# A change to a kernel

A Trainium2 kernel in raw Bass. Each change is traced through the code before it is run; then its result is given, and at the end why.

## The inputs

The reference program's inputs, by name, type and shape:

~~~text
x: float32 [8, 32, 512]
ctx_4096: float32 [8, 512, 512]
L0_xattn_W_lin1: float32 [64, 256]
L0_xattn_b_lin1: float32 [64]
L0_xattn_W_lin2: float32 [64, 256]
L0_xattn_b_lin2: float32 [64]
L0_xattn_W_conv1: float32 [32, 64]
L0_xattn_W_conv2: float32 [64, 64]
L0_xattn_W_conv3: float32 [32, 128]
L0_attn_bv_q: float32 [4, 128]
L0_attn_bv_k: float32 [4, 128]
L0_attn_bv_v: float32 [4, 128]
L0_ffn_w12: float32 [1024, 512]
L0_ffn_b12: float32 [1024]
L0_ffn_w3: float32 [512, 512]
L0_ffn_b3: float32 [512]
~~~

## The kernel

This version passes the check below. Parts that the changes do not touch are left out, as marked.

~~~python
from contextlib import ExitStack
from math import log, sqrt
import numpy as np
import concourse.bass as bass
from concourse import mybir
from concourse.alu_op_type import AluOpType as ALU
ACT = mybir.ActivationFunctionType
AX = mybir.AxisListType
F32 = mybir.dt.float32
F16 = mybir.dt.float16
BF16 = mybir.dt.bfloat16
I32 = mybir.dt.int32
B, C, N = 8, 32, 512
BH = 4
HALVES = B // BH
# ... lines 16 to 35 left out
def constants():
# ... lines 37 to 48 left out
    for _ in range(3):
        part = short(rest)
        rest = np.where(edge == far, 0.0, rest - part.astype(np.float64))
        parts.append(part)
# ... lines 53 to 69 left out
def build(nc, d):
    ctx = ExitStack()
    with ctx:
# ... lines 73 to 88 left out
        w3bd = sb("w3bd", [128, 4, 128], F32)
# ... lines 90 to 95 left out
        X = sb("X", [128, HALVES, N], F32)
# ... lines 97 to 127 left out
        for width in (CMP * N, CMP * N, CMP * 128, CMP * 128):
            operands.append(arena[:, at_:at_ + width])
# ... lines 130 to 141 left out
        for _ in range(2):
            khi.append(take(BH * HEADS * SW, F16).rearrange("p (b c) -> p b c", b=BH))
            klo.append(take(BH * HEADS * SW, F16).rearrange("p (b c) -> p b c", b=BH))
            Sx.append(take(BH * SW).rearrange("p (b s) -> p b s", b=BH))
            Frep.append(take(BH * NPAD).rearrange("p (b n) -> p b n", b=BH))
# ... lines 147 to 160 left out
        chunks = ys[:, 0, 0:128].bitcast(BF16).rearrange("p (c j) -> p c j", c=4)
        chunks_h = ys[0:64, 0, 128:192].bitcast(BF16).rearrange("p (c j) -> p c j", c=4)
        split_rows = ex[0:2 * B * NT, :, :].rearrange("p a b -> p (a b)")[:, 0:256].rearrange("p (a n) -> p a n", a=2)
        s_hi = sb("s_hi", [128, SW], F16)
        s_lo = sb("s_lo", [128, SW], F16)
        own = sb("own", [128, 2, 2 * B * NT], F32)
        take = carver(arena, 0)
        w12T = take(4 * 1024).rearrange("p (k m) -> p k m", k=4)
        w3T = take(4 * 512).rearrange("p (k m) -> p k m", k=4)
        bind, sgb = (take(3 * N).rearrange("p (a n) -> p a n", a=3) for _ in range(2))
        b12 = sb("b12", [128, 8], F32)
        F2 = take(2 * N).rearrange("p (a n) -> p a n", a=2)
        tmp = take(2 * N).rearrange("p (a n) -> p a n", a=2)
        b3row, causal = take(N), take(128)
        qkv = take(3 * N).rearrange("p (a n) -> p a n", a=3)
        qkT = take(8 * 128).rearrange("p (a n) -> p a n", a=8)
        sg = take(4 * 128).rearrange("p (a n) -> p a n", a=4)
        sgm = take(4 * 128).rearrange("p (a n) -> p a n", a=4)
        xn = take(2 * N).rearrange("p (a n) -> p a n", a=2)
        xnT = take(4 * 256).rearrange("p (a n) -> p a n", a=4)
        gate = take(4 * 256).rearrange("p (a n) -> p a n", a=4)
        x4T = take(4 * 256).rearrange("p (a n) -> p a n", a=4)
        outb = take(2 * N).rearrange("p (a n) -> p a n", a=2)
        res = take(2 * N).rearrange("p (a n) -> p a n", a=2)
        alpha = sb("alpha", [128, 12], F32)
        def spread(v, n):
# ... lines 187 to 193 stand in the diff
            "f0_ready f1_ready f2_ready fT_psum fT_hi fT_lo onehot sorted_psum sorted_sb sorted_low key_hi key_lo "
            "cen_done z_psum z_ready vT_psum vT_hi vT_lo "
            "x_main edge_done x_ready sc_ready mx_done d_ready e_ready sum_done r_ready a_ready aT_psum aT_sb "
            "v_psum v_sb y_psum ys_done ymax_done "
            "var_ready std_ready "
            "h3_psum x_updated att_in att_T att_Tc att_sc att_sg att_m att_o ffn_x ffn_T ffn_Tc "
            "ffn_h ffn_g ffn_x4 ffn_o out_ready").split()}
        block = ctx.enter_context(nc.Block())
        def chain(eng, name):
            count = [0]
            def link(ins):
                count[0] += 1
                ins.then_inc(S[name], 1)
                eng.wait_ge(S[name], count[0])
            return link
        PEEL = 6
        def pipeline(eng, p, step, lag, inserts):
            def insert(t):
                for work in inserts.get(t, ()):
                    work()
            for t in range(PEEL):
                step(p, t, (p + t) % 2)
                insert(t)
            end = STEPS - 1
            busy = [i for i in range(PEEL // 2, end // 2) if 2 * i in inserts or 2 * i + 1 in inserts]
            lo = PEEL // 2
            for pair in busy + [end // 2]:
                if lo < pair:
                    with eng.Fori(lo, pair) as i:
                        step(p, 2 * i, p % 2)
                        step(p, 2 * i + 1, 1 - p % 2)
                if pair < end // 2:
                    for t in (2 * pair, 2 * pair + 1):
                        step(p, t, (p + t) % 2)
                        insert(t)
                lo = pair + 1
            for t in range(end, STEPS + (lag if p == len(PASSES) - 1 else 0)):
                step(p, t, (p + t) % 2)
        def behind(stage, p, t, k):
            if not isinstance(t, int) or 0 <= t < STEPS:
                stage(p, t, k)
            elif t < 0 < p:
                stage(p - 1, STEPS + t, k)
        def features_ready(eng, u, l):
            eng.wait_ge(S["f0_ready" if l == 0 else "f1_ready"], 1 if l == 0 else u + 1)
        def freed(eng, s, name, lag=2):
            if not isinstance(s, int) or s >= lag:
                eng.wait_ge(S[name], s + 1 - lag)
        def past(eng, q, name, each=1):
            if q >= 2:
                eng.wait_ge(S[name], each * STEPS * (q - 1))
        OWN_AT = 10
        PASSES = [(u, l) for l in range(2) for u in range(HALVES)]
        Z_BEFORE = [0, 1, 2, 4, 6]
        ROOT_AT, FINISH_AT = 4, 5
# ... lines 249 to 255 stand in the diff
            return (ymax[:, 0:1], ymax[:, 1:2], ymax[:, 2:4], ymax[:, 0:2])[p]
        def spare_work(p, first, values, prepare, after, behind_by=0):
            plan = {t: list(work) for t, work in first.items()}
            if PASSES[p][1] == 0:
                for c in range(VC):
                    plan.setdefault(c + behind_by, []).append(lambda c=c: values(p, c))
            if p + 1 < len(PASSES):
                for j in range(PREP):
# ... lines 264 to 270 stand in the diff
            return bass.AP(v.tensor, v.offset, [v.ap[0]] + step_list)
        def by_head(v):
            return v.rearrange("p (b s h) -> p b h s", b=BH, h=HEADS)
        def heads(v):
            return v.rearrange("p (b h) -> p b h", b=BH)
        def spread(v, n):
            return bass.AP(v.tensor, v.offset, list(v.ap) + [[0, n]])
        def four(v):
            return v.rearrange("p (a n) -> p a n", a=4)
        SORT_BANK = (6, 7)
        VAL_BANK, Y_BANK = 4, 5
        @block.sync
        def _(sp):
            ctx4 = d["ctx_4096"]
            for c in range(3):
                sp.dma_start(crd[8 * c:8 * c + 8, :], ctx4[:, c, :]).then_inc(S["coords"], 16)
            sp.dma_start(to_points, d["c_to_points"]).then_inc(S["first_consts"], 16)
            for b in range(B):
                sp.dma_start(xyz[16 * b:16 * b + 16, :, :], ctx4[b, 0:3, :].rearrange("c (p j) -> p c j", j=32))\
                    .then_inc(S["points_in"], 16)
            sp.dma_start(npoint[:, :], d["c_n"]).then_inc(S["first_consts"], 16)
            for u in range(HALVES):
                sp.dma_start(X[:, u, :], d["x"][BH * u:BH * u + BH].rearrange("b c n -> (b c) n"))\
                    .then_inc(S["x_in"], 16)
            for dst, name in ((ident, "c_ident"), (headmask, "c_headmask"), (iota, "c_iota")):
                sp.dma_start(dst[:, :], d[name]).then_inc(S["consts"], 16)
# ... lines 297 to 349 left out
                key_rows_of(j)
            for p, (u, l) in enumerate(PASSES):
                F = features(u, l)
                features_ready(sp, u, l)
                sp.wait_ge(S["zeroed"], 5)
                past(sp, p, "x_ready")
                for m in range(M):
                    for b in range(BH):
                        sp.dma_start(Frep[p % 2][C * m:C * m + C, b, 0:N], F[C * b:C * b + C, :])\
                            .then_inc(S[f"frep{p % 2}"], 16)
            sp.wait_ge(S["v_psum"], STEPS * 3)
            sp.wait_ge(S["x_ready"], STEPS * 3)
            for i, name in enumerate(("bv_q", "bv_k", "bv_v")):
                row = d[name].rearrange("h e -> (h e)")
                sp.dma_start(bind[:, i, :], bass.AP(row.tensor, row.offset, [[0, 128], [1, N]]))\
                    .then_inc(S["bind_in"], 16)
            b3 = d["b3"]
            sp.dma_start(b3row, bass.AP(b3.tensor, b3.offset, [[0, 128], [1, N]])).then_inc(S["bind_in"], 16)
            sp.dma_start(causal, d["c_causal"]).then_inc(S["bind_in"], 16)
            sp.dma_start(w12T, d["w12T"].rearrange("(k p) m -> p k m", p=128)).then_inc(S["ffn_w"], 16)
            sp.dma_start(w3T, d["w3T"].rearrange("(k p) m -> p k m", p=128)).then_inc(S["ffn_w"], 16)
            for u in range(HALVES):
                sp.wait_ge(S["out_ready"], u + 1)
                sp.dma_start(d["out"][BH * u:BH * u + BH].rearrange("b c n -> (b c) n"), outb[:, u, :])\
                    .then_inc(S["stored"], 16)
            sp.wait_ge(S["stored"], 16 * HALVES)
# ... lines 376 to 385 stand in the diff
                for dst, src in ((w3bd[o, 0, o], d["w3cT"][0:C, :]), (w3bd[o, 1, o], d["w3cT"][C:2 * C, :]),
                                 (w3bd[r:r + 64, 2 + b // 2, o], d["w3cT"][2 * C:4 * C, :])):
                    pool.dma_start(dst, src).then_inc(S["weights"], 16)
            pool.dma_start(b12[:, :], d["b12"]).then_inc(S["weights"], 16)
            g.memset(z[:, :, :, N:NPAD], 0.0).then_inc(S["zeroed"], 1)
            pool.wait_ge(S["own_ready"], 1)
            def lower_differences(j):
                i, slot, half = j - BH, j % 4, j % 2
                pool.wait_ge(S[f"rows_in{slot}"], 16 * (i // 4) + 16)
                freed(pool, i, "dve_counted")
                for nt in range(NT):
                    g.tensor_scalar(low_dif[:, 4 * half + nt, :], key_rows[:, slot, 1, :], -1.0,
                                    own[:, 1, NT * j + nt:NT * j + nt + 1], ALU.mult, ALU.add)\
                        .then_inc(S["low_ready"], 1)
            for j in range(BH, 2 * B):
                lower_differences(j)
            pool.wait_ge(S["ranked"], 1)
            for k in range(2):
                g.memset(Sx[k][:, :, 0:LEFT], 0.0)
                g.memset(Sx[k][:, :, LEFT + N + 4:SW], 0.0).then_inc(S["zeroed"], 1)
                g.memset(Frep[k][:, :, N:NPAD], 0.0).then_inc(S["zeroed"], 1)
            def form_x(p, t, k):
                s = STEPS * p + t
                sx, fr = Sx[p % 2], Frep[p % 2]
                freed(pool, s, "sc_ready")
                if isinstance(t, int) and t == 0:
                    pool.wait_ge(S[f"frep{p % 2}"], 16 * 16 * (p // 2 + 1))
                    pool.wait_ge(S["sorted_sb"], 3 * BH * (p + 1))
                src = window(sx[:, 0, :], G * t, [[SW, BH], [1, G], [1, K]])
                cen = window(fr[:, 0, :], G * t, [[NPAD, BH], [1, G], [0, K]])
                out = xq[:, k, :].rearrange("p (b n i) -> p b n i", b=BH, n=G)
                ins = g.tensor_tensor(out, src, cen, ALU.subtract)
                if isinstance(t, int) and t == 0:
                    ins.then_inc(S["x_main"], 1)
                    pool.wait_ge(S["x_main"], p + 1)
                    for n in range(LEFT):
                        w = LEFT - n
                        ins = g.tensor_tensor(out[:, :, n, 0:w], window(sx[:, 0, :], n + K, [[SW, BH], [0, w]]),
                                              window(fr[:, 0, :], n, [[NPAD, BH], [0, w]]), ALU.subtract)
                        if n < LEFT - 1:
                            ins.then_inc(S["edge_done"], 1)
                    pool.wait_ge(S["edge_done"], (LEFT - 1) * (p + 1))
                ins.then_inc(S["x_ready"], 1)
            def normalise(p, t, k):
                s = STEPS * p + t
                pool.wait_ge(S["r_ready"], s + 1)
                freed(pool, s, "aT_psum")
                g.tensor_tensor(by_head(at[0:ROWS, k, :]), by_head(ex[0:ROWS, k, :]),
                                spread(heads(rs[0:ROWS, k, :]), SPAN), ALU.mult).then_inc(S["a_ready"], 1)
            def step(p, t, k):
                if isinstance(t, int) and t + 1 >= STEPS:
                    if t + 1 == STEPS and p + 1 < len(PASSES):
                        form_x(p + 1, 0, 1 - k)
# ... lines 439 to 447 stand in the diff
            roots = [0]
            def root(n):
                roots[0] += 1
                act.wait_ge(S["var_ready"], roots[0])
                nc.scalar.activation(rstd[:, 0:n], mv[:, 0:n, 1], ACT.Sqrt, bias=eps_col[:, 0:1])\
                    .then_inc(S["std_ready"], 1)
            act.wait_ge(S["dve_link"], 3)
            act.wait_ge(S["consts"], 16 * 3)
            nc.scalar.copy(ident16[:, :], ident[:, :]).then_inc(S["ident16_ready"], 1)
            def prepare(q, j):
                u, l = PASSES[q]
                par = q % 2
                def sorted_out(b):
                    act.wait_ge(S["sorted_psum"], NT * (BH * q + b + 1))
                    if b == 0:
                        act.wait_ge(S["zeroed"], 5)
                        past(act, q, "x_ready")
                        past(act, q, "v_psum")
                    n = 3 * (BH * q + b)
                    nc.scalar.copy(Sx[par][:, b, LEFT:LEFT + N], bank[SORT_BANK[b % 2]][:, :]).then_inc(S["sorted_sb"], 1)
                    act.wait_ge(S["sorted_sb"], n + 1)
                    nc.scalar.copy(Sx[par][:, b, LEFT + N:LEFT + N + 4],
                                   window(Sx[par][:, b, :], LEFT + N - 1, [[0, 4]])).then_inc(S["sorted_sb"], 1)
                    act.wait_ge(S["sorted_sb"], n + 2)
                    if q or b:
# ... lines 473 to 494 left out
                elif j == 1:
                    act.wait_ge(S["fT_psum"], q + 1)
                    if q:
                        act.wait_ge(S["sorted_psum"], NT * BH * q)
                    nc.scalar.copy(fT[:, 0, :], bank[6][:, :]).then_inc(S["fT_hi"], 1)
                elif j == 3:
                    z_out(0)
                elif j == 6 and l == 1:
                    z_out(1)
                for b in range(BH):
                    at_ = j - 7 - NT * b
                    if at_ in (3, 4) and (q or b < 2):
                        keys_low(b, 2 * (at_ - 3))
                for b in range(BH):
                    at_ = j - 7 - NT * b
                    if at_ == 0:
                        sorted_out(b)
                    elif at_ in (1, 2):
                        by_heads(khi, Sx[par][:, b, :], b, 2 * (at_ - 1), "key_hi")
            def value_columns(p, c):
                act.wait_ge(S["vT_psum"], VC * p + c + 1)
                if p:
                    act.wait_ge(S["v_psum"], STEPS * p)
                nc.scalar.copy(vT[:, 0, VCW * c:VCW * c + VCW], bank[6 + c % 2][:, 0:VCW]).then_inc(S["vT_hi"], 1)
            def gates(u):
                for m in range(4):
                    act.wait_ge(S["ffn_h"], 4 * u + m + 1)
# ... lines 522 to 540 stand in the diff
                O = OUTS[l]
                act.wait_ge(S["folded"], 2 * l + 1)
                link(nc.scalar.activation(wfull[l], bank[0][:, 0:O], ACT.Copy, scale=W_SCALE))
                link(nc.scalar.copy(wv_hi[l][:, :], wfull[l]))
                nc.scalar.copy(wback[l], wv_hi[l][:, :]).then_inc(S["fold_taken"], 1)
                act.wait_ge(S["folded"], 2 * l + 2)
                for b in range(BH):
                    r = slice(C * b, C * b + C)
                    nc.scalar.copy(wcen[l][r, O * b:O * b + O], bank[1][r, 0:O])
                    nc.scalar.mul(wdif[l][r, O * b:O * b + O], bank[1][r, 64:64 + O], -1.0)
                nc.scalar.copy(bias[l][:, :], bank[1][:, 128:129]).then_inc(S["fold_taken"], 1)
                if l == 0:
                    root(2)
            for j in range(4):
                prepare(0, j)
            def count(j, i4):
                act.wait_ge(S["cmp_ready"], j + 1)
                for nt in range(NT):
                    ins = nc.scalar.activation(bank[i4 + nt][:, :], bank[i4 + nt][:, :], ACT.Sign,
                                               accum_out=counts[:, bass.ds(NT * j + nt, 1)])
                ins.then_inc(S["act_counted"], 1)
            with act.Fori(0, CMP // 2) as i:
                count(2 * i, 0)
                count(2 * i + 1, 4)
            for j in range(4, PREP):
                prepare(0, j)
# ... lines 567 to 572 left out
            def factors(p, t, k):
                s, O = STEPS * p + t, OUTS[PASSES[p][1]]
# ... lines 575 to 580 left out
            def step(p, t, k):
                behind(exponentials, p, t, k)
                behind(factors, p, t - 2, k)
            for p in range(len(PASSES)):
                first = {ROOT_AT: [lambda p=p: root(PASSES[p - 1][1] + 1)]} if p else {}
                pipeline(act, p, step, 2, spare_work(p, first, value_columns, prepare, after))
            root(2)
            for j in range(AFTER):
                after(1, j)
            gates(1)
        @block.tensor
        def _(pe):
            def cols(v, start, n):
                return v[:, bass.ds(start, n)]
            def prepare(q, j):
                u, l = PASSES[q]
# ... lines 597 to 625 left out
                elif j in (1, 2):
                    pe.wait_ge(S["cen_done"], 2 * q + 2)
                    centre(0, j - 1)
                elif j in (4, 5) and l == 1:
# ... lines 630 to 646 left out
                        ins = nc.tensor.matmul(bank[6 + c % 2][C * b:C * b + C, 0:VCW], w[0][:, :],
                                               keys[p % 2][:, b, VCW * c:VCW * c + VCW], start=(i == 0), stop=(i == 2))
                ins.then_inc(S["vT_psum"], 1)
            def ffn_hidden(u, m):
                for branch in range(2):
                    for c in range(4):
                        col = 128 * (m + 4 * branch)
                        ins = nc.tensor.matmul(bank[m][:, 128 * branch:128 * branch + 128], w12T[:, c, col:col + 128],
                                               xnT[:, c, 128 * u:128 * u + 128], start=(c == 0), stop=(c == 3))
                ins.then_inc(S["ffn_h"], 1)
            def ffn_out(u, m):
                pe.wait_ge(S["ffn_x4"], 4 * u + m + 1)
                ins = nc.tensor.matmul(bank[4 + u][:, :], x4T[:, m, 128 * u:128 * u + 128], w3T[:, m, :],
                                       start=(m == 0), stop=(m == 3))
                if m == 3:
                    ins.then_inc(S["ffn_o"], 1)
            def after(u, j):
                if j == 0:
                    if u == 0:
                        pe.wait_ge(S["weights"], 16 * (3 * BH + 1))
                        pe.wait_ge(S["sorted_sb"], 3 * BH * len(PASSES))
                    else:
                        pe.wait_ge(S["ffn_Tc"], 1)
                    parts = (FX[:, u, :], F1[:, u, :], F2[:, 0, :], F2[:, 1, :])
                    for i, f in enumerate(parts):
                        if i >= 2:
# ... lines 673 to 686 stand in the diff
                                               start=True, stop=True)
                    ins.then_inc(S["att_sc"], 1)
# ... lines 689 to 695 stand in the diff
                                               qkv[:, 2, 128 * h:128 * h + 128], start=True, stop=True)
                    ins.then_inc(S["att_o"], 1)
# ... lines 698 to 704 stand in the diff
                                                  ident[:, :])
                    ins.then_inc(S["ffn_T"], 1)
            pe.wait_ge(S["first_consts"], 32)
            pe.wait_ge(S["scales_ready"], 1)
            for c in range(3):
                ins = nc.tensor.matmul(bank[7][:, 2 * c:2 * c + 2], to_points[:, 128 * c:128 * c + 128], cs[:, 0:5:4],
                                       start=True, stop=True)
            ins.then_inc(S["scales_psum"], 1)
            pe.wait_ge(S["fold_in"], 16 * 6)
            for l in range(2):
                O = OUTS[l]
                if l:
                    pe.wait_ge(S["fold_taken"], 2)
                for m in range(M):
                    slot = PERMS[l].index(m)
                    ins = nc.tensor.matmul(bank[0][C * m:C * m + C, 0:O], wlin[l][:, 4 * C + slot:8 * C:4],
                                           wconvT[l][:, 0:O], start=True, stop=True)
                ins.then_inc(S["folded"], 1)
                for b in range(BH):
                    for kind in range(2):
                        for slot in range(M):
                            nc.tensor.matmul(bank[1][C * b:C * b + C, 64 * kind:64 * kind + O],
                                             wlin[l][:, 4 * C * kind + slot:4 * C * (kind + 1):4],
                                             wconvT[l][:, 0:O], start=(slot == 0), stop=(slot == M - 1))
                nc.tensor.matmul(bank[1][:, 128:129], wconvT[l], blin[l][:, :], start=True, stop=True)\
                    .then_inc(S["folded"], 1)
# ... lines 731 to 790 left out
            def values(p, t, k):
                l, par = PASSES[p][1], p % 2
# ... lines 793 to 808 left out
            def products(p, t, k):
                l = PASSES[p][1]
# ... lines 811 to 820 left out
            def step(p, t, k):
# ... lines 822 to 826 left out
            for p in range(len(PASSES)):
                pipeline(pe, p, step, 3, spare_work(p, {}, value_columns, prepare, after))
            pe.wait_ge(S["ffn_w"], 32)
            pe.wait_ge(S["d_ready"], STEPS * len(PASSES))
            pe.wait_ge(S["aT_sb"], STEPS * len(PASSES))
            ffn_hidden(0, 0)
            ffn_hidden(0, 1)
            after(1, 0)
            ffn_hidden(0, 2)
            ffn_hidden(0, 3)
            pe.wait_ge(S["ymax_done"], STEPS * len(PASSES))
            for j in range(1, AFTER):
                after(1, j)
# ... lines 840 to 847 left out
        def _(dve):
            v = nc.vector
            link = chain(dve, "dve_link")
# ... lines 851 to 863 left out
            v.tensor_reduce(c1(0), crd, AX.X, ALU.min)
            link(v.tensor_reduce(c1(1), crd, AX.X, ALU.max))
            link(v.tensor_tensor(c1(2), c1(1), c1(0), ALU.subtract))
            link(v.tensor_scalar(c1(2), c1(2), 1e-6, None, ALU.add))
            top = float(2 ** BITS - 1)
            v.tensor_scalar(c1(9), c1(2), 4097.0, None, ALU.mult)
            link(v.reciprocal(c1(3), c1(2)))
            v.tensor_tensor(c1(10), c1(9), c1(2), ALU.subtract)
            link(v.tensor_scalar(c1(4), c1(3), top, None, ALU.mult))
            v.tensor_tensor(c1(5), c1(9), c1(10), ALU.subtract)
            link(v.tensor_scalar(c1(13), c1(4), 4097.0, None, ALU.mult))
            v.tensor_tensor(c1(6), c1(2), c1(5), ALU.subtract)
            link(v.tensor_tensor(c1(14), c1(13), c1(4), ALU.subtract))
            link(v.tensor_tensor(c1(7), c1(13), c1(14), ALU.subtract))
            v.tensor_tensor(c1(8), c1(4), c1(7), ALU.subtract)
            link(v.tensor_tensor(c1(11), c1(5), c1(7), ALU.mult))
            link(v.tensor_scalar(c1(11), c1(11), -1.0, top, ALU.mult, ALU.add))
            for x, y, to in ((5, 8, 12), (6, 7, 13), (6, 8, 14)):
                ins = v.tensor_tensor(c1(to), c1(x), c1(y), ALU.mult)
            link(ins)
            for to in (12, 13, 14):
                link(v.tensor_tensor(c1(11), c1(11), c1(to), ALU.subtract))
            link(v.tensor_tensor(c1(12), c1(11), c1(3), ALU.mult))
            v.tensor_tensor(c1(4), c1(4), c1(12), ALU.add).then_inc(S["scales_ready"], 1)
# ... lines 888 to 890 left out
            for c in range(3):
                ins = v.tensor_scalar(xyz[:, c, :], xyz[:, c, :], scales[:, 2 * c:2 * c + 1],
                                      scales[:, 2 * c + 1:2 * c + 2], ALU.subtract, ALU.mult)
# ... lines 894 to 897 left out
            link(v.tensor_tensor(xyz_r, xyz_r, xyz_up, ALU.subtract))
# ... lines 899 to 917 left out
            def cut(w, out, name, rows=128):
# ... lines 919 to 926 left out
                for j in range(4):
                    ins = v.tensor_scalar(out[:, j, :], T[:, j, :], float(2 ** (8 * j + 8)), None, ALU.mult)
# ... lines 929 to 932 left out
            for u in range(HALVES):
                link(v.bn_stats(bst[:, u, 0, :], X[:, u, :]))
# ... lines 935 to 937 left out
            for u in range(HALVES):
                ins = v.tensor_scalar(FX[:, u, :], X[:, u, :], mv[:, u, 0:1], rstd[:, u:u + 1], ALU.subtract, ALU.mult)
            ins.then_inc(S["f0_ready"], 1)
            for l in range(2):
                dve.wait_ge(S["fold_taken"], 2 * l + 1)
                v.tensor_tensor(wv_lo[l][:, :], wfull[l], wback[l], ALU.subtract).then_inc(S["folded_low"], 1)
            def fT_low(q):
                v.tensor_tensor(fT[:, 1, :], bank[6][:, :], fT[:, 0, :], ALU.subtract).then_inc(S["fT_lo"], 1)
# ... lines 946 to 974 left out
            v.tensor_scalar(split[:, 0, :], T3[:, 0, :], float(2 ** 15), None, ALU.mult)
# ... lines 976 to 981 left out
            for j in range(BH, 2 * B):
                i, slot, half = j - BH, j % 4, j % 2
                dve.wait_ge(S[f"rows_in{slot}"], 16 * (i // 4) + 16)
                for nt in range(NT):
                    dve.wait_ge(S["low_ready"], NT * i + nt + 1)
                    c, r = NT * j + nt, 2 * B * NT + NT * j + nt
                    ins = v.scalar_tensor_tensor(low_dif[:, 4 * half + nt, :], key_rows[:, slot, 0, :],
                                                 own[:, 0, c:c + 1], low_dif[:, 4 * half + nt, :],
                                                 ALU.subtract, ALU.is_lt, accum_out=ranks[:, r:r + 1])
# ... lines 991 to 993 left out
            v.tensor_scalar(ranks[:, 0:CMP * NT], counts[:, :], -0.5, 0.5 * (N - 1), ALU.mult, ALU.add)\
                .then_inc(S["ranked"], 1)
            dve.wait_ge(S["ranked"], 1)
            def prepare(q, j):
                u, l = PASSES[q]
# ... lines 999 to 1011 left out
                for b in range(BH):
                    at_ = j - 8 - NT * b
                    if at_ == 0:
# ... lines 1015 to 1017 left out
                        v.tensor_tensor(s_lo[:, :], Sx[par][:, b, :], s_hi[:, :], ALU.subtract)\
                            .then_inc(S["sorted_low"], 1)
                    elif at_ == 1 and q == 0 and b >= 2:
                        dve.wait_ge(S["sorted_low"], b + 1)
                        for h in range(HEADS):
                            ins = v.tensor_scalar(klo[par][:, b, h::HEADS], s_lo[:, :], headmask[:, h:h + 1], None,
                                                  ALU.mult)
                        ins.then_inc(S["key_lo"], 1)
            def value_columns(p, c):
                w = slice(VCW * c, VCW * c + VCW)
                dve.wait_ge(S["vT_hi"], VC * p + c + 1)
                v.tensor_tensor(vT[:, 1, w], bank[6 + c % 2][:, 0:VCW], vT[:, 0, w], ALU.subtract)\
                    .then_inc(S["vT_lo"], 1)
            def finish(p):
                u, l = PASSES[p]
                inverse_root(l + 1)
                for g in range(l + 1):
                    y = ymax_of(p)[:, g, 0:N]
                    link(v.tensor_scalar(y, y, mv[:, g, 0:1], rstd[:, g:g + 1],
                                         ALU.subtract, ALU.mult))
                    dst = F1[:, u, :] if l == 0 else F2[:, g, :]
                    v.scalar_tensor_tensor(dst, y, 0.2, y, ALU.mult, ALU.max)\
                        .then_inc(S["f1_ready" if l == 0 else "f2_ready"], 1)
            def stats(src):
                link(v.bn_stats(lst[:, :], src))
                to_root(v.bn_aggr(mv[:, 0, :], lst[:, :]))
            def gated(u):
                w = slice(128 * u, 128 * u + 128)
                for m in range(4):
                    dve.wait_ge(S["ffn_g"], 4 * u + m + 1)
                    v.scalar_tensor_tensor(x4T[:, m, w], bank[m][:, 128:256], b12[:, 4 + m:5 + m], gate[:, m, w],
                                           ALU.add, ALU.mult).then_inc(S["ffn_x4"], 1)
            def ffn_store(u):
                dve.wait_ge(S["ffn_o"], u + 1)
# ... lines 1052 to 1093 stand in the diff
                    v.tensor_tensor(res[:, u, :], x, b3row, ALU.add).then_inc(S["x_updated"], 1)
                    if u == 1:
                        dve.wait_ge(S["x_updated"], 2)
                        ffn_store(0)
            for j in range(PREP):
                prepare(0, j)
            def softmax_in(p, t, k):
                s = STEPS * p + t
                sc = by_head(bank[k][0:ROWS, 0:BH * COLS])
                dve.wait_ge(S["sc_ready"], s + 1)
                v.tensor_reduce(heads(mx[0:ROWS, k, :]), sc, AX.X, ALU.max).then_inc(S["mx_done"], 1)
                dve.wait_ge(S["mx_done"], s + 1)
                freed(dve, s, "e_ready")
                v.tensor_tensor(by_head(dif[0:ROWS, k, :]), sc,
                                spread(heads(mx[0:ROWS, k, :]), SPAN), ALU.subtract).then_inc(S["d_ready"], 1)
            def softmax_sum(p, t, k):
                s = STEPS * p + t
                dve.wait_ge(S["e_ready"], s + 1)
                v.tensor_reduce(heads(sm[0:ROWS, k, :]), by_head(ex[0:ROWS, k, :]),
                                AX.X, ALU.add).then_inc(S["sum_done"], 1)
                dve.wait_ge(S["sum_done"], s + 1)
                freed(dve, s, "a_ready")
                v.reciprocal(rs[0:ROWS, k, :], sm[0:ROWS, k, :]).then_inc(S["r_ready"], 1)
            def outputs(p, t, k):
                l, par = PASSES[p][1], p % 2
                s, w = STEPS * p + t, ROWS * (l + 1)
                dve.wait_ge(S["y_psum"], s + 1)
                if isinstance(t, int) and t == 0:
                    dve.wait_ge(S["z_ready"], Z_BEFORE[p + 1])
                freed(dve, s, "ymax_done")
                def by_point(a):
                    return a.rearrange("p (g n i) -> p g n i", g=l + 1, n=G)
                v.tensor_tensor(by_point(ys[:, k, 0:w]), by_point(bank[Y_BANK][:, 0:w]),
                                window(z[:, par, 0, :], G * t, [[NPAD, l + 1], [1, G], [0, K]]), ALU.add)\
                    .then_inc(S["ys_done"], 1)
                dve.wait_ge(S["ys_done"], s + 1)
                real = LAST_ROWS if isinstance(t, int) and t == STEPS - 1 else ROWS
                for g in range(l + 1):
                    v.bn_stats(bst[:, g, bass.ds(t, 1), :], ys[:, k, ROWS * g:ROWS * g + real])
                v.tensor_reduce(ymax_of(p)[:, :, bass.ds(G * t, G)], by_point(ys[:, k, 0:w]),
                                AX.X, ALU.max).then_inc(S["ymax_done"], 1)
            def variance(p):
                dve.wait_ge(S["ymax_done"], STEPS * (p + 1))
                for g in range(PASSES[p][1] + 1):
                    ins = v.bn_aggr(mv[:, g, :], bst[:, g, :, :].rearrange("p a b -> p (a b)"))
                to_root(ins)
                dve.wait_ge(S["var_ready"], variances[0])
            def step(p, t, k):
# ... lines 1142 to 1149 stand in the diff
            for j in range(AFTER):
                after(1, j)
            gated(1)
            ffn_store(1)
def kernel(**inputs):
    import concourse.bacc as bacc
    from concourse.bass_utils import run_bass_kernel_spmd
    pre = "L0_"
    arrays = {
        "x": inputs["x"], "ctx_4096": inputs["ctx_4096"],
        "wl0": inputs[pre + "xattn_W_lin1"], "wl1": inputs[pre + "xattn_W_lin2"],
        "bl0": inputs[pre + "xattn_b_lin1"], "bl1": inputs[pre + "xattn_b_lin2"],
        "wc0T": np.transpose(inputs[pre + "xattn_W_conv1"]), "wc1T": np.transpose(inputs[pre + "xattn_W_conv2"]),
        "w3cT": np.transpose(inputs[pre + "xattn_W_conv3"]),
        "bv_q": inputs[pre + "attn_bv_q"], "bv_k": inputs[pre + "attn_bv_k"], "bv_v": inputs[pre + "attn_bv_v"],
        "w12T": np.transpose(inputs[pre + "ffn_w12"]), "b12": np.transpose(np.reshape(inputs[pre + "ffn_b12"], (8, 128))),
        "w3T": np.transpose(inputs[pre + "ffn_w3"]), "b3": inputs[pre + "ffn_b3"],
        **constants(),
    }
    arrays = {f"in_{k}": np.ascontiguousarray(v) for k, v in arrays.items()}
    nc = bacc.Bacc("TRN2", target_bir_lowering=False, num_devices=1)
    d = {k[3:]: nc.dram_tensor(k, a.shape, mybir.dt.from_np(a.dtype), kind="ExternalInput").ap()
         for k, a in arrays.items()}
    d["out"] = nc.dram_tensor("out", (B, C, N), F32, kind="ExternalOutput").ap()
    build(nc, d)
    result = run_bass_kernel_spmd(nc, [arrays], core_ids=[0])
    return result.results[0]["out"]
~~~

## The check

Each version is built for the chip and then run in the instruction-level simulator with its race detector on. The run must end, and the outputs must be finite and agree with the reference within bounds. A version can fail by a data race, a semaphore race, a deadlock, NaN or inf, wrong values, a read of memory that it has not written, or a refusal by the build. The simulator fills memory that was never written with NaN and refuses most reads of bytes that still belong to an earlier tile.

## Change 1, to the kernel above

~~~diff
--- before.py
+++ after.py
@@ -187,7 +187,7 @@
             return bass.AP(v.tensor, v.offset, list(v.ap) + [[0, n]])
         S = {name: sem(name) for name in (
             "coords x_in consts masks fold_in key_rows_in weights first_consts points_in chunk_out chunk_in split_out split_in rows_in0 rows_in1 rows_in2 rows_in3 "
-            "bind_in ffn_w frep0 frep1 stored "
+            "bind_in ffn_w alpha_ready bound frep0 frep1 stored "
             "scales_ready scales_psum chunks_done chunks_h_done chunk_h_in split_done own_psum own_ready cmp_ready act_counted low_ready dve_counted ranked "
             "folded fold_taken folded_low zeroed ident16_ready "
             "dve_link act_link pool_link "
@@ -249,7 +249,7 @@
         VC = 5
         VCW = VW // VC
         PREP = 24
-        AFTER = 10
+        AFTER = 16
         def features(u, l):
             return FX[:, u, :] if l == 0 else F1[:, u, :]
         def ymax_of(p):
@@ -264,7 +264,7 @@
                     plan.setdefault(7 + j, []).append(lambda j=j: prepare(p + 1, j))
             else:
                 for j in range(AFTER):
-                    plan.setdefault(7 + 2 * j, []).append(lambda j=j: after(0, j))
+                    plan.setdefault(11 + 2 * j, []).append(lambda j=j: after(0, j))
             return plan
         def window(base, n0, step_list):
             v = base[:, bass.ds(n0, 1)]
@@ -376,10 +376,10 @@
         @block.gpsimd
         def _(pool):
             g = nc.gpsimd
+            link = chain(pool, "pool_link")
             for dst, name in ((rows_ind, "c_rows"), (inner_mask, "c_inner"), (edge_mask, "c_edge")):
                 pool.dma_start(dst[:, :], d[name]).then_inc(S["masks"], 16)
-            g.memset(w3bd[:, :, :], 0.0).then_inc(S["pool_link"], 1)
-            pool.wait_ge(S["pool_link"], 1)
+            link(g.memset(w3bd[:, :, :], 0.0))
             for b in range(BH):
                 o = slice(C * b, C * b + C)
                 r = 64 * (b % 2)
@@ -439,9 +439,27 @@
                 else:
                     form_x(p, t + 1, 1 - k)
                 behind(normalise, p, t - 1, 1 - k)
+            def binding(a, i):
+                wb, sgn = (x[:, a, :].rearrange("p (h e) -> p h e", h=4) for x in (bind, sgb))
+                if i == 0:
+                    pool.wait_ge(S["alpha_ready"], a + 1)
+                    link(g.tensor_scalar(sgn, wb, 0.0, 2.0, ALU.is_ge, ALU.mult))
+                elif i == 1:
+                    link(g.tensor_scalar(sgn, sgn, -1.0, None, ALU.add))
+                elif i == 2:
+                    link(g.tensor_tensor(sgn, sgn, spread(alpha[:, 4 * a:4 * a + 4], 128), ALU.mult))
+                elif i == 3:
+                    link(g.tensor_tensor(sgn, sgn, wb, ALU.subtract))
+                else:
+                    g.tensor_tensor(wb, sgn, wb, ALU.add).then_inc(S["bound"], 1)
             form_x(0, 0, 0)
             for p in range(len(PASSES)):
-                pipeline(pool, p, step, 1, {})
+                spare = {}
+                if p == len(PASSES) - 1:
+                    for a in range(3):
+                        for i in range(5):
+                            spare[6 + 5 * a + i] = [lambda a=a, i=i: binding(a, i)]
+                pipeline(pool, p, step, 1, spare)
         @block.scalar
         def _(act):
             link = chain(act, "act_link")
@@ -522,19 +540,19 @@
                     nc.scalar.activation(gate[:, m, 128 * u:128 * u + 128], bank[m][:, 0:128], ACT.Silu,
                                          bias=b12[:, m:m + 1]).then_inc(S["ffn_g"], 1)
             def after(u, j):
-                if j in (1, 2, 7):
+                if j in (1, 3, 12):
                     root(1)
-                    if u == 1 and j == 2:
+                    if u == 1 and j == 3:
                         gates(0)
-                elif j == 4:
+                elif j == 7:
                     for a in range(2):
                         act.wait_ge(S["att_T"], 2 * u + a + 1)
                         nc.scalar.copy(qkT[:, 4 * a:4 * a + 4, :], four(bank[6 + a][:, :])).then_inc(S["att_Tc"], 1)
-                elif j == 5:
+                elif j == 9:
                     act.wait_ge(S["att_sc"], u + 1)
                     nc.scalar.activation(sg[:, :, :], four(bank[6][:, :]), ACT.Sigmoid, scale=4.0 * 128 ** -0.5)\
                         .then_inc(S["att_sg"], 1)
-                elif j == 9:
+                elif j == 15:
                     act.wait_ge(S["ffn_T"], u + 1)
                     nc.scalar.copy(xnT[:, :, 128 * u:128 * u + 128], four(bank[6][:, :])).then_inc(S["ffn_Tc"], 1)
             for l in range(2):
@@ -673,14 +691,14 @@
                             pe.wait_ge(S["f2_ready"], 2 * u + i - 1)
                         ins = nc.tensor.matmul(bank[6][:, :], w3bd[:, i, :], f, start=(i == 0), stop=(i == 3))
                     ins.then_inc(S["h3_psum"], 1)
-                elif j == 3:
-                    pe.wait_ge(S["att_in"], u + 1)
+                elif j == 6:
+                    pe.wait_ge(S["att_in"], 2 * u + 1)
                     for a in range(2):
                         for h in range(4):
                             ins = nc.tensor.transpose(bank[6 + a][:, 128 * h:128 * h + 128],
                                                       qkv[:, a, 128 * h:128 * h + 128], ident[:, :])
                         ins.then_inc(S["att_T"], 1)
-                elif j == 4:
+                elif j == 8:
                     pe.wait_ge(S["att_Tc"], 2 * u + 2)
                     for h in range(4):
                         ins = nc.tensor.matmul(bank[6][:, 128 * h:128 * h + 128], qkT[:, 4 + h, :], qkT[:, h, :],
@@ -689,7 +707,8 @@
                     if u == 1:
                         ffn_out(0, 0)
                         ffn_out(0, 1)
-                elif j == 6:
+                elif j == 11:
+                    pe.wait_ge(S["att_in"], 2 * u + 2)
                     pe.wait_ge(S["att_m"], u + 1)
                     for h in range(4):
                         ins = nc.tensor.matmul(bank[7][:, 128 * h:128 * h + 128], sgm[:, h, :],
@@ -698,7 +717,7 @@
                     if u == 1:
                         ffn_out(0, 2)
                         ffn_out(0, 3)
-                elif j == 8:
+                elif j == 14:
                     pe.wait_ge(S["ffn_x"], u + 1)
                     for c in range(4):
                         ins = nc.tensor.transpose(bank[6][:, 128 * c:128 * c + 128], xn[:, u, 128 * c:128 * c + 128],
@@ -1052,42 +1071,35 @@
                 v.tensor_tensor(outb[:, u, :], bank[4 + u][:, :], res[:, u, :], ALU.add).then_inc(S["out_ready"], 1)
             def after(u, j):
                 x = X[:, u, :]
-                if j == 0 and u == 0:
-                    dve.wait_ge(S["bind_in"], 16 * 5)
-                    wb, sgn = (a.rearrange("p a (h e) -> p (a h) e", h=4) for a in (bind, sgb))
-                    link(v.tensor_reduce(alpha[:, :], wb, AX.X, ALU.add, apply_absolute_value=True))
-                    link(v.tensor_scalar(alpha[:, :], alpha[:, :], 1.0 / 128, None, ALU.mult))
-                    link(v.tensor_scalar(sgn, wb, 0.0, 2.0, ALU.is_ge, ALU.mult))
-                    link(v.tensor_scalar(sgn, sgn, -1.0, None, ALU.add))
-                    link(v.tensor_tensor(sgn, sgn, spread(alpha[:, :], 128), ALU.mult))
-                    link(v.tensor_tensor(sgn, sgn, wb, ALU.subtract))
-                    link(v.tensor_tensor(wb, sgn, wb, ALU.add))
-                elif j == 1:
+                if j == 1:
                     dve.wait_ge(S["h3_psum"], u + 1)
                     stats(bank[6][:, :])
                 elif j == 2:
                     inverse_root(1)
                     link(v.tensor_scalar(tmp[:, 0, :], bank[6][:, :], mv[:, 0, 0:1], rstd[:, 0:1], ALU.subtract, ALU.mult))
                     link(v.scalar_tensor_tensor(tmp[:, 1, :], tmp[:, 0, :], 0.2, tmp[:, 0, :], ALU.mult, ALU.max))
+                elif j == 3:
                     link(v.tensor_tensor(x, x, tmp[:, 1, :], ALU.add))
                     stats(x)
-                elif j == 3:
+                elif j == 4:
                     inverse_root(1)
                     link(v.tensor_scalar(xn[:, u, :], x, mv[:, 0, 0:1], rstd[:, 0:1], ALU.subtract, ALU.mult))
-                    for a in range(3):
+                elif j in (5, 6):
+                    dve.wait_ge(S["bound"], 2 + j - 5)
+                    for a in ((0, 1), (2,))[j - 5]:
                         ins = v.tensor_tensor(qkv[:, a, :], xn[:, u, :], bind[:, a, :], ALU.mult)
                     ins.then_inc(S["att_in"], 1)
-                    if u == 1:
+                    if u == 1 and j == 6:
                         gated(0)
-                elif j == 5:
+                elif j == 10:
                     dve.wait_ge(S["att_sg"], u + 1)
                     v.tensor_tensor(sgm[:, :, :], sg[:, :, :], window(causal, 0, [[0, 4], [1, 128]]), ALU.mult)\
                         .then_inc(S["att_m"], 1)
-                elif j == 7:
+                elif j == 12:
                     dve.wait_ge(S["att_o"], u + 1)
                     link(v.tensor_tensor(x, bank[7][:, :], x, ALU.add))
                     stats(x)
-                elif j == 8:
+                elif j == 13:
                     inverse_root(1)
                     v.tensor_scalar(xn[:, u, :], x, mv[:, 0, 0:1], rstd[:, 0:1], ALU.subtract, ALU.mult)\
                         .then_inc(S["ffn_x"], 1)
@@ -1142,8 +1154,18 @@
                 behind(outputs, p, t - 4, k)
                 behind(softmax_sum, p, t - 1, 1 - k)
                 behind(softmax_in, p, t, k)
+            def binding_scales(a):
+                if a == 0:
+                    dve.wait_ge(S["bind_in"], 16 * 5)
+                al = alpha[:, 4 * a:4 * a + 4]
+                link(v.tensor_reduce(al, bind[:, a, :].rearrange("p (h e) -> p h e", h=4), AX.X, ALU.add,
+                                     apply_absolute_value=True))
+                v.tensor_scalar(al, al, 1.0 / 128, None, ALU.mult).then_inc(S["alpha_ready"], 1)
             for p in range(len(PASSES)):
                 first = {3: [lambda p=p: variance(p - 1)], FINISH_AT: [lambda p=p: finish(p - 1)]} if p else {}
+                if p == len(PASSES) - 1:
+                    for a in range(3):
+                        first[6 + a] = [lambda a=a: binding_scales(a)]
                 pipeline(dve, p, step, 4, spare_work(p, first, value_columns, prepare, after, 1))
             variance(len(PASSES) - 1)
             finish(len(PASSES) - 1)
~~~

### Trace

1. Hunks in order.
 - S gains `alpha_ready` and `bound`.
 - `AFTER` goes from 10 to 16, and the insert times of `after(0, j)` go from `7 + 2 * j` to `11 + 2 * j`.
 - gpsimd gets `link = chain(pool, "pool_link")`, and the `w3bd` memset uses it.
 - gpsimd gets `binding(a, i)` on `bind`, `sgb`, `alpha`, placed at t=6..20 of the last pass.
 - The scalar `after` stages move from 1,2,4,5,7,9 to 1,3,7,9,12,15.
 - The tensor stages move from 3,4,6,8 to 6,8,11,14 (banks 6 and 7), and `att_in` now counts two per u.
 - The vector block loses the seven-instruction j==0 work. Its stages are split, and `qkv` forms in j=5 (a=0,1) and j=6 (a=2) behind `bound`.
 - The vector block gets `binding_scales(a)` at t=6,7,8 of the last pass.

2. Are all 16 stages emitted? `pipeline` inserts only at t<6 and in pairs below `end // 2`; the range from `end` on has no inserts. The last stage sits at 11+30=41, so STEPS must be at least 43. The line that sets STEPS is left out. The printed shapes bound it. Right padding is 4 columns after LEFT, which suggests K = LEFT+5. `ys[:, 0, 128:192]` needs at least 192 columns, consistent with two groups of ROWS=G*K between 96 and 128. With K=10, G is 10 to 12, and the largest, 12, gives ceil(512/12)=43. Then `end`=42, `busy` covers pairs 3..20, and t=41 is in pair 20. It fits exactly. K=10 is an inference, so a small doubt stays.

3. `pool_link`: does the new chain disturb the memset? `link` does `then_inc(S[name], 1)` and waits for count 1, as the removed lines did. The four links per a then count 2..5, 6..9, 10..13. Inserts run outside `eng.Fori`, so these static counts are each executed once. For the pool, pairs 3..10 are unrolled and one Fori runs from 11 to `end // 2`. That closes.

4. Who writes `alpha` before the pool reads it? `binding_scales(a)` reduces `bind[:, a, :]` into `al` through `link`, which waits, then scales in place with `.then_inc(S["alpha_ready"], 1)`. `binding(a, 0)` has `pool.wait_ge(S["alpha_ready"], a + 1)`. For a=0,1,2 the waits are 1,2,3, all increments come from one engine in order, and `alpha[:, 4a:4a+4]` is disjoint per a. The pool's overwrite of `wb` at i=4 follows the reduce that read it, since that reduce is linked before the increment.

5. Is the pool ordered after the DMA into `bind`? Only the vector engine waits, `dve.wait_ge(S["bind_in"], 16 * 5)` in a==0. Five DMAs give 80, the full count, so all five have landed; the Trainium skill's DMA page says only the full increment shows that. The pool inherits it through `alpha_ready`.

6. Does the pool's write of `sgb` hit a live buffer? `sgb` lies in the arena at float offsets 7680 to 9216, reused from earlier buffers. SP loads `bind` only after `S["v_psum"], STEPS * 3` and `S["x_ready"], STEPS * 3`, the end of pass 2's tensor and pool readers. The `sgb` write stays behind `bind_in`, as the removed vector code was, and additionally behind `alpha_ready`. The carver offsets of the parity buffers are left out, but this write's ordering past SP's waits is unchanged.

7. RAW within `binding`: i=0 writes `sgn`, i=1, 2 and 3 rewrite it, each through `link`, so each waits for the one before. i=4 reads `sgn` and `wb`, writes `wb` and increments `bound`. The Trainium skill's GPSIMD page warns that consecutive Pool instructions are no barrier between cores; here every pair has a wait, and each lane stays in its partition. All operands are SBUF fp32, so there is no PSUM access. `spread(alpha[:, 4a:4a+4], 128)` gives [128,4,128], matching the (h e) view. Multiply, add and subtract already run on this engine; for `is_ge` in a gpsimd `tensor_scalar` the Trainium skill does not say, which leaves a residue.

8. `bound`: vector j=5 waits 2+0=2 and reads a=0,1; j=6 waits 3 and reads a=2. The pool increments at t=10, 15, 20; the vector waits are at t=21 and 23. For the pool to reach t=20 it needs `r_ready` of step 19, made in vector step 20. There is no cycle. In `after(1, ...)` the count is already 3.

9. Can the earlier `bind_in` wait at t=6 hang? SP needs pass 2's last `v_psum`, which the tensor engine reaches within its lag of 3, about t=3 of pass 3, and `x_ready` of pass 2, already formed. Neither needs vector t=7 or later. No loop.

10. `att_in`: increments at j=5 and j=6 give 1,2 for u=0 and 3,4 for u=1. Tensor j=6 waits 2u+1 (1, 3) and transposes a=0,1; j=11 waits 2u+2 (2, 4) before reading `qkv[:, 2]`. For u=1 the overwrite of `qkv` follows vector (0,12), which waited `att_o` 1, so the tensor reads of u=0 are done.

11. The stage chain for u=0 in times:
 - h3 at tensor t=11 and stats at vector 13; root at scalar 13 and inverse at vector 15.
 - stats at vector 17, root at scalar 17, inverse at vector 19, `qkv` at 21 and 23.
 - transposes at tensor 23, copies at scalar 25, scores at tensor 27, sigmoid at scalar 29.
 - mask at vector 31, output at tensor 33, stats and root at 35, `ffn_x` at 37, transposes at tensor 39, `ffn_Tc` at scalar 41.

 Each wait points to an equal or earlier t. At equal t=13, 17 and 35 the scalar engine waits on a vector insert whose own step needs no later scalar work. The root order 1,3,12 matches vector stats at 1,3,12.

12. Banks. Bank 6 is rewritten at j=6 after vector j=2 read it (through `att_in`), at j=8 after `att_Tc`, at j=14 after the sigmoid read (`att_sg`, `att_m`, `att_o`, `ffn_x`), and at (1,0) after `ffn_Tc` 1. Bank 7 is rewritten at j=11 behind `att_Tc`, and at (1,6) after vector (0,12) read it. No two engines meet unordered.

13. The tail. `ffn_hidden(0, 0)` reads `xnT` before tensor (1,0) waits `ffn_Tc`. The printed guard is `aT_sb` at STEPS*4. If the scalar `factors` stage increments it (its body is left out), lag 2 puts the last one at t=44, after the copy at 41, on a strict FIFO engine. The margin shrank from about 19 steps to 3 but the order holds. `gates(0)` at scalar (1,3), `gated(0)` at vector (1,6) after its `att_in`, and `ffn_out` at tensor (1,8) and (1,11) run forwards without a loop.

14. Removed block: its only wait, `bind_in`, moved to `binding_scales(0)`, and it also covers `causal` and `b3row`, read later by the same engine. The split j==2/j==3 keeps `tmp[:, 1]` linked, and `xn` at j=4 is linked before j=5. The arithmetic is the same.

15. Weighing: no fault is found. The riskiest new access is the pool's in-place rewrite of `bind` beside vector reads, closed by `alpha_ready` before it and `dve.wait_ge(S["bound"], 2 + j - 5)` after it. The remaining doubts are the exact fit at t=41 and `is_ge` on gpsimd. The forecast is that the version will pass.

Verdict before the run: it passes the check (chance of passing: 87 in 100).

### Result

The version passed the check.

## Why change 1 passed

A near version deadlocked:

~~~text
DeadlockException: Deadlock detected!
simulate(): machine quiescent with 39 timeline(s) still parked — deadlock:
  core 0 I-12286: parked on SemWait { wait: SyncWait { sync_type: semaphore, id: 120, ant_name: Some("bound"), wait_mode: sem_ge_imm, wait_value: Some(3), wait_reg: None }, receive_overhead_ns: 11 }
  core 0 I-219: parked on SemWait { wait: SyncWait { sync_type: semaphore, id: 198, ant_name: Some("out_ready"), wait_mode: sem_ge_imm, wait_value: Some(1), wait_reg: None }, receive_overhead_ns: 0 }
[cut]
~~~

From that version to this one:

~~~diff
--- before.py
+++ after.py
@@ -265,5 +265,5 @@
             else:
                 for j in range(AFTER):
-                    plan.setdefault(9 + 2 * j, []).append(lambda j=j: after(0, j))
+                    plan.setdefault(11 + 2 * j, []).append(lambda j=j: after(0, j))
             return plan
         def window(base, n0, step_list):
@@ -1085,7 +1085,6 @@
                     inverse_root(1)
                     link(v.tensor_scalar(xn[:, u, :], x, mv[:, 0, 0:1], rstd[:, 0:1], ALU.subtract, ALU.mult))
-                    if u == 0:
-                        dve.wait_ge(S["bound"], 3)
                 elif j in (5, 6):
+                    dve.wait_ge(S["bound"], 2 + j - 5)
                     for a in ((0, 1), (2,))[j - 5]:
                         ins = v.tensor_tensor(qkv[:, a, :], xn[:, u, :], bind[:, a, :], ALU.mult)
~~~

The pool and vector engines advance in lockstep through the softmax. `normalise(p, t - 1, 1 - k)` in the pool's step t waits for `r_ready`, which `softmax_sum(p, t - 1, 1 - k)` posts in the vector's step t. So a vector insert at step t may wait only for pool inserts at step t or earlier. The code itself sets this rule.

`bound` rises at pool inserts t=10, 15 and 20. Here `dve.wait_ge(S["bound"], 2 + j - 5)` asks for 2 at t=11+10=21 and for 3 at t=11+12=23, both after the matching increment.

The near version asked for 3 inside j==4, at t=9+8=17. The vector had then posted `r_ready` only through step 16. The pool stops in step 18, where `normalise` needs step 17, so the insert at t=20 is never reached and `bound` stays at 2. The message shows that: a park on `bound` with `wait_value: Some(3)`, likely the vector's wait. I-219, parked on `out_ready` 1, is the store on sync that follows from it.

The shift to `11 + 2 * j` alone would not help: j==4 would stand at t=19, still before 20 (not run). By count, the moved wait alone suffices, with 2 asked at 19 and 3 at 21 (not run).

On a chip. No chip run of this version is shown, and a pass in the simulator leaves that open.

The trace in hindsight. The forecast was right. Step 8 decided it: increments at t=10, 15, 20 against waits at t=21 and 23, with `r_ready` of step 19 made in vector step 20. It is the same dependence that stopped the near version. Step 2 rested on a guessed K=10 for a left-out STEPS, and step 13 on the left-out `factors` body. The pass shows that the build took `is_ge` on gpsimd and that the simulated run met no fault in the late stages; it does not print STEPS or who increments `aT_sb`.

To carry over. When work moves to another engine inside software-pipelined loops, compare the step index of each wait with the step of the insert that meets it, and check that the producer can reach that step without a later step of the waiting engine.
